# A change to a kernel

A Trainium2 kernel in raw Bass. Each change is traced through the code before it is run; then its result is given, and at the end why.

## The inputs

From the reference program:

~~~python
kernel_name = 'mk_flamingo_gated_d2_seqx_r8_b63ef2'
~~~

The reference program's inputs, by name, type and shape:

~~~text
x: float32 [8, 256, 256]
ctx_2048: float32 [8, 64, 256]
g_xattn: float32 [2]
g_ffn: float32 [2]
L0_xattn_Wq: float32 [256, 256]
L0_xattn_Wg: float32 [256, 256]
L0_xattn_bg: float32 [256]
L0_xattn_Wkv: float32 [512, 256]
L0_xattn_Wo: float32 [256, 256]
L0_ffn_router_w: float32 [8, 256]
L0_ffn_w_gate: float32 [8, 256, 176]
L0_ffn_w_up: float32 [8, 256, 176]
L0_ffn_w_down: float32 [8, 176, 256]
L0_ffn_sw_gate: float32 [256, 704]
L0_ffn_sw_up: float32 [256, 704]
L0_ffn_sw_down: float32 [704, 256]
L0_ffn_shared_gate_w: float32 [256]
L1_xattn_Wq: float32 [256, 256]
L1_xattn_bq: float32 [256]
L1_xattn_Wkv: float32 [256, 512]
L1_xattn_bkv: float32 [512]
L1_xattn_Wp: float32 [256, 256]
L1_xattn_bp: float32 [256]
L1_ffn_router_w: float32 [16, 256]
L1_ffn_gate_w: float32 [16, 176, 256]
L1_ffn_up_w: float32 [16, 176, 256]
L1_ffn_down_w: float32 [16, 256, 176]
L1_ffn_shared_gate_w: float32 [704, 256]
L1_ffn_shared_up_w: float32 [704, 256]
L1_ffn_shared_down_w: float32 [256, 704]
L1_ffn_se_gate_w: float32 [1, 256]
~~~

## The kernel

This version passes the check below. Parts that the changes do not touch are left out, as marked.

~~~python
from contextlib import ExitStack
import concourse.bass as bass
from concourse import mybir
F32 = mybir.dt.float32
F16 = mybir.dt.float16
I32 = mybir.dt.int32
U32 = mybir.dt.uint32
ACT = mybir.ActivationFunctionType
ALU = mybir.AluOpType
AX = mybir.AxisListType.X
P = 128
D = 256
# ... lines 13 to 23 left out
def gated_flamingo(nc, a, out):
    T = a["x"].shape[0]
    NT = T // P
# ... lines 27 to 40 left out
    TOPK = (2, 4)
    NG = tuple(((T * TOPK[l] + E[l] * (P - 1)) // P + 1) // 2 for l in range(2))
# ... lines 43 to 47 left out
    with ExitStack() as ctx:
# ... lines 49 to 121 left out
        bst2 = sb("bst2", [P, 2, 2, 16])
        tga = sb("tga", [P, 2])
        sgate = sb("sgate", [P, NT])
        best = sb("best", [P, NT, 8])
        expert_k = sb("expert_k", [P, NT, 8], U32)
        past_f = sb("past_f", [1, 2, 4])
        past_i = sb("past_i", [1, 2, 4], I32)
        past_seen = sb("past_seen", [1, 2, 4])
        texp = sb("texp", [1, max(NS)], I32)
        tile_e = sb("tile_e", [P, P], F16)
        texpf = sb("texpf", [P, max(NS)])
        phase = sem("phase")
        const_ready = sem("const_ready")
        ld_x = sem("ld_x"); ld_ctx = sem("ld_ctx"); ld_w0 = sem("ld_w0"); ld_w1 = sem("ld_w1")
        ld_small = sem("ld_small"); ld_rw = sem("ld_rw")
        hi_done = sem("hi_done"); lo_done = sem("lo_done")
        tg_ready = sem("tg_ready")
        stg_loaded = [sem(f"stg_loaded{i}") for i in range(4)]
        stg_split = [sem(f"stg_split{i}") for i in range(4)]
        shared_ready = [sem(f"shared_ready{l}") for l in range(2)]
        experts_ready = [sem(f"experts_ready{l}") for l in range(2)]
        shared_used = sem("shared_used"); experts_used = sem("experts_used")
        zeroed = [sem(f"zeroed{l}") for l in range(2)]
        stats_ready = sem("stats_ready"); rstd_ready = sem("rstd_ready")
        out_done = sem("out_done")
        block = ctx.enter_context(nc.Block())
        def steps(eng, total, unroll, lead, tail, fn):
            rounds = (total - lead - tail) // unroll
            for s in range(lead):
                fn(0, s)
            if rounds > 0:
                with eng.Fori(0, rounds) as i:
                    for s in range(unroll):
                        fn(i * unroll, lead + s)
            for s in range(lead + rounds * unroll, total):
                fn(0, s)
        def at_least(eng, s, base, n):
            if isinstance(base, int) and base + n <= 0:
                return
            assert isinstance(base, int) or n > 0, "a wait on a register's value has to be positive"
            if isinstance(s, Count):
                s, n = s.sem, n + s.start
            if isinstance(base, int):
                if base + n > 0:
                    eng.wait_ge(s, base + n)
            else:
                eng.wait_ge(s, base + n)
        def meet(eng, n):
            eng.drain().then_inc(phase, 1)
            eng.wait_ge(phase, 3 * n)
        brow32 = xnf[0:1, 0:3, :]
        w0f, w1f, ctxf = reg32[:, 0:2560], reg32[:, 2560:4608], reg32[:, 4608:5632]
        w0v = w0f.rearrange("p (c n) -> p c n", c=C)
        W0_PARTS = (slice(2 * D, 4 * D), slice(0, 2 * D), slice(4 * D, 5 * D))
        w1v = w1f.rearrange("p (c n) -> p c n", c=C)
        rwf = [reg32[:, 5632:5632 + C * 9], reg32[:, 5664:5664 + C * 17]]
        def inside(base, s, lo, hi):
            return not isinstance(base, int) or lo <= base + s < hi
        def bc(ap, n):
            return ap.unsqueeze(len(ap.shape)).broadcast_to(list(ap.shape) + [n])
        kv_ps = sem("kv_ps"); kv_parts = sem("kv_parts"); kv_k = sem("kv_k"); kv_kh = sem("kv_kh")
        kv_kl = sem("kv_kl"); sum_ps = sem("sum_ps"); sum_f = sem("sum_f"); sum_hi = sem("sum_hi")
        nm_ready = sem("nm_ready"); rows_ready = sem("rows_ready")
        a_xn = sem("a_xn"); a_xT = sem("a_xT"); a_xh = sem("a_xh"); a_xl = sem("a_xl"); a_qg = sem("a_qg")
        a_act = sem("a_act"); a_phi = sem("a_phi"); a_phih = sem("a_phih"); a_phil = sem("a_phil")
        a_nd = sem("a_nd"); a_og = sem("a_og"); a_ogT = sem("a_ogT"); a_ogh = sem("a_ogh")
        a_ogl = sem("a_ogl"); a_out = sem("a_out"); a_x = sem("a_x")
        la_e, la_r, la_phi, la_att, la_og = (low32[:, i] for i in range(5))
        la_t = (low32[:, 5], low32[:, 6])
        la_z = sm[:, 0:2, :]
        la_x = [(wkh[:, 2 * u], wkh[:, 2 * u + 1]) for u in range(2)]
        la_ph, la_pl, la_oh, la_ol = (wkh[:, 4 + i] for i in range(4))
        def stats(*tiles):
            nc.vector.drain()
            for n, t in enumerate(tiles):
                nc.vector.bn_stats(bst[:, n, :], x_sb[:, t, :])
            nc.vector.drain()
            for n, t in enumerate(tiles):
                nc.vector.bn_aggr(mv[:, t, :], bst[:, n, :])
        def stats_end(first, end):
# ... lines 202 to 208 stand in the diff
                for n, (i, j) in enumerate(HL):
                    last = nc.tensor.matmul(out_, lhs(i, c), rhs(j, c), start=(c == 0 and n == 0 and not begun),
                                            stop=(c == C - 1 and n == 2 and not more))
            return last
        def bias_row(out_, row):
            for h in range(2):
                last = nc.tensor.matmul(out_, ones_h[0:1, :], row[0:1, h, :], start=False, stop=(h == 1))
            return last
        KSH = SFULL + 1
        BLK = T // 512
        NSH = BLK * KSH
        HALF = KSH
        HR = 4
        def both(name, *first):
            s = sem(name)
            return Count(s, 0), Count(s, first[0])
        r_xn = both("r_xn", NT // 2)
        r_xT = both("r_xT", NT // 2)
        r_xh = both("r_xh", NT // 2)
        r_xl = both("r_xl", NT // 2)
        r_lg = both("r_lg", NT // 2)
        r_lgc = both("r_lgc", NT // 2)
        r_xd = both("r_xd", NT // 2)
        r_nm = both("r_nm", 1)
        r_shift = both("r_shift", 1)
        r_exp = both("r_exp", 1)
        r_sel = both("r_sel", 1)
        r_wd = both("r_wd", 1)
        r_count = both("r_count", 1)
        r_past = both("r_past", 1)
        r_texp = both("r_texp", 1)
        r_slots = both("r_slots", 1)
        r_rows = both("r_rows", TOPK[0])
        r_list = both("r_list", 1)
        r_numbers = both("r_numbers", 1)
        r_ids = both("r_ids", 1)
        r_place = both("r_place", 1)
        r_tiles = both("r_tiles", 1)
        stored = both("stored", 16 * (NT // 2))
        wstored = both("wstored", 32)
        s_gu = both("s_gu", NSH)
        s_silu = both("s_silu", NSH)
        s_h = both("s_h", NSH)
        s_hh = both("s_hh", NSH)
        s_hl = both("s_hl", NSH)
        s_d = both("s_d", NSH)
        s_accr = both("s_accr", BLK)
        e_xT = both("e_xT", NG[0])
        e_xh = both("e_xh", NG[0])
        e_xl = both("e_xl", NG[0])
        e_gu = both("e_gu", NG[0])
        e_silu = both("e_silu", NG[0])
        e_h = both("e_h", NG[0])
        e_hT = both("e_hT", NG[0])
        e_hh = both("e_hh", NG[0])
        e_hl = both("e_hl", NG[0])
        e_d = both("e_d", NG[0])
        e_y = both("e_y", NG[0])
        XR = 4
        CR = 4
        e_ld = list(zip(*(both(f"e_ld{u}", 32 * len(range(u, NG[0], XR))) for u in range(XR))))
        e_st = list(zip(*(both(f"e_st{u}", 16 * len(range(u, NG[0], 2))) for u in range(2))))
        c_ld, sum_ld = (list(w) for w in zip(*(both(f"c_ld{r}", 16 * TOPK[0] * NT // CR) for r in range(CR))))
        sum_ld += [Count(sem(f"sum_ld{r}"), 0) for r in range(CR, NT // 2)]
        high_ld = [Count(s.sem, s.start + 32 * len(range(u, NG[1], XR))) for u, s in enumerate(e_ld[1])]
        c_used = both("c_used", NT)
        xnf_flat = xnf[:, :, :].rearrange("p t d -> p (t d)")
        xg = [xnf_flat[:, 0:2 * XR * PK[l]].rearrange("p (r d) -> p r d", d=PK[l]) for l in range(2)]
        onehot_r = xnf_flat.bitcast(F16).rearrange("p (k r t) -> p k r t", k=4, t=NT)
        onehot_c = [w0_as_f32.bitcast(F16)[:, 0:TOPK[l] * NT * NS[l]].rearrange("p (k j t) -> p k j t", k=TOPK[l], t=NT)
                    for l in range(2)]
        numbers = [w.rearrange("p (r t) -> p r t", t=NT) for w in
                   (region[:, half - 5120:half - 5120 + P * NT], ctxT[:, :, :, :].rearrange("p h c n -> p (h c n)"))]
        yb = [w0_as_f32[:, 512 * u:512 * (u + 1)] for u in range(2)]
        expert_of = [w0_as_f32[:, 1024:1024 + NS[l] * E[l]].rearrange("p (j e) -> p j e", e=E[l]) for l in range(2)]
        stg_flat = stg[:, :, :].rearrange("p s n -> p (s n)")
        wqp32 = wqp[:, :, :, :].rearrange("p h c n -> p (h c n)").bitcast(F32)
        yr = [xnf_flat[:, r * 2 * D:(r + 1) * 2 * D].rearrange("p (k d) -> p k d", d=D) for r in range(CR)]
        y_sum = [w[:, n * D:(n + 1) * D] for w, tiles in ((stg_flat, 8), (wqp32, 4), (xnf_flat[:, 12 * D:16 * D], 4))
                 for n in range(tiles)]
        y_high = [reg32[:, t * D:(t + 1) * D] for t in range(NT)]
# ... lines 290 to 513 left out
                rows_dve(dve, l, s - CHOICES - 3)
            elif s == LIST_STEP[l] - 1:
                tiles_dve(dve, l)
            elif s == LIST_STEP[l]:
                list_dve(dve, l)
        def route_part_pe(pe, l, s):
            k_ = TOPK[l]
            if s == CHOICES + 1:
                counts_pe(pe, l)
            elif s == CHOICES + 3:
                tiles_pe(pe, l)
            elif CHOICES + 4 <= s < CHOICES + 4 + k_:
                list_pe(pe, l, s - CHOICES - 4)
        def table_dma(sp, l):
            for j in range(NT // 2):
                at_least(sp, r_xn[l], 0, j + 1)
                at_least(sp, r_xd[l], 0, j + 1)
                sp.dma_start(token_rows(xw[l], 2 * j, 2, slice(0, D)), xnf[:, 2 * j:2 * j + 2, :]).then_inc(stored[l].sem, 16)
            at_least(sp, r_wd[l], 0, 1)
            for i in range(2):
                t = i * NT // 2
                sp.dma_start(token_rows(xw[l], t, NT // 2, slice(D, PK[l])), ex[:, t:t + NT // 2, 0:E[l]])\
                    .then_inc(wstored[l].sem, 16)
        def zero_fill(sp, l):
            sp.dma_start(xw[l][T // 2:T // 2 + P, :], zero[:, 0:PK[l]]).then_inc(zeroed[l], 16)
        ZERO_PARTS = 16
        def zero_slots(sp, n):
            tiles = NS[1] // ZERO_PARTS
            sp.dma_start(ys[1][n * tiles * P:(n + 1) * tiles * P, :].rearrange("(n p) d -> n p d", p=P),
                         xw[1][T // 2:T // 2 + P, 0:D].unsqueeze(0).broadcast_to([tiles, P, D])).then_inc(table_zeroed, 16)
        def rows_dma(sp, l):
            for g in range(NG[l]):
                at_least(sp, e_y[l], 0, g + 1)
                sp.dma_start(ys[l][2 * g * P:(2 * g + 2) * P, :].rearrange("(n p) d -> p n d", p=P),
                             yb[g % 2].rearrange("p (n d) -> p n d", n=2)).then_inc(e_st[l][g % 2].sem, 16)
                if l == 0 and g % 3 == 1 and g // 3 < LOOP_ITEMS:
                    load_item(sp, FIRST_ITEMS + 4 + g // 3)
        def out_dma(sp):
            for t in range(NT):
                at_least(sp, c_used[1], 0, t + 1)
                at_least(sp, s_accr[1], 0, t // 4 + 1)
                sp.dma_start(out.rearrange("(t p) d -> t p d", p=P)[t], x_sb[:, t, :]).then_inc(out_done, 16)
        def ffn_pool(pl, l):
            def gather(g):
                at_least(pl, e_h[l], 0, g + 1 - XR)
                for n in range(2):
                    nc.gpsimd.indirect_dma_start(xg[l][:, 2 * (g % XR) + n, :], None, xw[l][:, :],
                                                 bass.IndirectOffsetOnAxis(ap=ids[:, 2 * g + n:2 * g + n + 1], axis=0))\
                        .then_inc(e_ld[l][g % XR].sem, 16)
            if l == 0:
                split_items(pl, 0, FIRST_ITEMS)
            at_least(pl, r_ids[l], 0, 1)
            at_least(pl, stored[l], 0, 16 * (NT // 2))
            at_least(pl, wstored[l], 0, 32)
            pl.wait_ge(zeroed[l], 16)
            for g in range(NG[l]):
                gather(g)
                n = g - 2
                if l == 0 and n >= 0 and n // 3 < LOOP_ITEMS:
                    split_part(pl, FIRST_ITEMS + n // 3, n % 3)
        def needed_rows(pl, end):
            at_least(pl, r_place[1], 0, 1)
            pl.wait_ge(past_ready, 1)
            past = [nc.gpsimd.value_load(past_i[0:1, u, end:end + 1], min_val=0, max_val=8 * NG[1] - 16) for u in range(2)]
            for u in range(2):
                at_least(pl, e_st[1][u], past[u], 16)
                nc.gpsimd.tensor_tensor(past_seen[:, u, end:end + 1], mhalf[0:1, 0:1], mhalf[0:1, 0:1], ALU.add)
        def stored_rows(pl, l):
            at_least(pl, r_place[l], 0, 1)
            for u in range(2):
                at_least(pl, e_st[l][u], 0, 16 * len(range(u, NG[l], 2)))
        def gather_rows(pl, t):
            r = t % CR
            at_least(pl, c_used[0], 0, t + 1 - CR)
            for k in range(TOPK[0]):
                nc.gpsimd.indirect_dma_start(yr[r][:, k, :], None, ys[0][:, :],
                                             bass.IndirectOffsetOnAxis(ap=place[:, k, t:t + 1], axis=0))\
                    .then_inc(c_ld[r].sem, 16)
        def gather_tile(pl, place_, k, t, done, add=False):
            nc.gpsimd.indirect_dma_start(place_[t], None, ys[1][:, :],
# ... lines 594 to 600 stand in the diff
            if t % 2 == 0:
                at_least(pl, sum_ld[t // 2], 0, 32)
# ... lines 603 to 613 stand in the diff
            for t in range(ROWS_AHEAD):
                write_low(pl, t)
            needed_rows(pl, 1)
            for t in range(ROWS_AHEAD, NT):
                add_low(pl, t - ROWS_AHEAD)
                write_low(pl, t)
            needed_rows(pl, 2)
# ... lines 621 to 630 stand in the diff
            return 6 if l == 1 and s // KSH % 2 else 4
        def sums_ahead(l):
            return 2 if l == 1 else 1
        LOW_AT = P // 2
        DOWN_PARTS = ((P, 0, 0, 0), (P, 0, 0, 1), (P, 1, 0, 0), (LOW_AT + EREM, 0, 1, 0), (LOW_AT + EREM, 0, 1, 1))
        def ffn_pe(pe, l):
            def shared_gate_up(s):
                u, k, b = s % 2, s % KSH, s // KSH
                at_least(pe, s_h[l], 0, s - 1)
                for h in range(2 if k < SFULL else 1):
                    last = mm3(PS[:, 2 * u + h, :], lambda i, c: sgu[:, i, c, (2 * k + h) * P:(2 * k + h + 1) * P],
                               lambda j, c: xnT[:, j, c, b * 512:(b + 1) * 512])
                last.then_inc(s_gu[l].sem, 1)
            def shared_down(s):
                k, v = s % KSH, s % HR
                at_least(pe, s_hl[l], 0, s + 1)
                if k == 0:
                    at_least(pe, s_accr[l], 0, s // KSH + 1 - sums_ahead(l))
                first = shared_sums(l, s)
                for i in range(4):
                    for n, (h, j) in enumerate(HL if k < SFULL else HL[:2]):
                        last = nc.tensor.matmul(PS[:, first + i // 2, i % 2 * D:(i % 2 + 1) * D],
                                                wkh[:, HR * h + v, i * P:(i + 1) * P],
                                                sdn[:, j, k, :], start=(k == 0 and n == 0 and i % 2 == 0),
                                                stop=(k == KSH - 1 and n == 1), skip_group_check=True)
                last.then_inc(s_d[l].sem, 1)
            at_least(pe, r_lgc[l], 0, NT // 2)
            pe.wait_ge(shared_ready[l], 1)
            for s in range(FIRST_STEPS[l]):
                route_part_pe(pe, l, s)
                if s < HALF:
                    shared_gate_up(s)
                if 2 <= s < HALF + 2:
                    shared_down(s - 2)
            pe.wait_ge(experts_ready[l], 1)
            at_least(pe, r_tiles[l], 0, 1)
            at_least(pe, s_h[l], 0, HALF)
            at_least(pe, s_accr[l], 0, HALF // KSH)
            at_least(pe, r_ids[l], 0, 1)
            def transposes(base, s):
                at_least(pe, e_ld[l][s % XR], base * 8, 32 * (s // XR + 1))
                for n in range(2):
                    for c in range(C):
                        last = nc.tensor.transpose(PS[:, 4 + s % 2, (2 * n + c) * P:(2 * n + c + 1) * P],
                                                   xg[l][:, 2 * (s % XR) + n, c * P:(c + 1) * P], idf[:, :])
                last.then_inc(e_xT[l].sem, 1)
            def experts(base, s):
                j = slice(2 * (base + s), 2 * (base + s) + 2) if isinstance(base, int) else bass.ds(base * 2 + 2 * s, 2)
                return nc.values_load_multi_w_load_instructions(
                    texp[0:1, j], [mybir.EngineType.PE], min_val=0, max_val=E[l] - 1,
                    skip_runtime_bounds_check_because="the table's entries are clamped to E - 1 where it is written")[1]
            def group(base, s):
                u = s % 2
                if inside(base, s, 0, NG[l] - 1):
                    transposes(base, s + 1)
                if inside(base, s, 0, NG[l]):
                    e = experts(base, s)
                    at_least(pe, e_xl[l], base, s + 1)
                    for n in range(2):
                        last = mm3(PS[:, 2 * u + n, 0:EG], lambda i, c: wkh[:, 2 * u + i, (2 * n + c) * P:(2 * n + c + 1) * P],
                                   lambda h, c: GU[l][:, bass.ds(e[n], 1), h, c, :].rearrange("p o n -> p (o n)"))
                    last.then_inc(e_gu[l].sem, 1)
                at_least(pe, e_hl[l], base, s - 1)
                if inside(base, s, 1, NG[l] + 1):
                    at_least(pe, e_h[l], base, s)
                    for n in range(2):
                        for c in range(C):
                            last = nc.tensor.transpose(PS[:, 6, (2 * c + n) * P:(2 * c + n + 1) * P],
                                                       wk1[:, 3 - u, n * EI + c * P:n * EI + (c + 1) * P], idf[:, :])
                    last.then_inc(e_hT[l].sem, 1)
                if inside(base, s, 2, NG[l] + 2):
                    e = experts(base, s - 2)
                    at_least(pe, e_y[l], base, s - 2)
                    for n in range(2):
                        for p, (r, i, c, h) in enumerate(DOWN_PARTS):
                            last = nc.tensor.matmul(PS[:, 7, n * D:(n + 1) * D],
                                                    wkh[0:r, 4 + 2 * u + i, (2 * c + n) * P:(2 * c + n + 1) * P],
                                                    DN[l][0:r, bass.ds(e[n], 1), h, c, :].rearrange("p o n -> p (o n)"),
                                                    start=(p == 0), stop=(p == len(DOWN_PARTS) - 1))
                    last.then_inc(e_d[l].sem, 1)
# ... lines 711 to 770 left out
        def ffn_dve(dve, l):
# ... lines 772 to 791 left out
            def combine_low(*tiles):
                dve.drain()
                for t in tiles:
                    at_least(dve, sum_ld[t // 2], 0, 64)
                    add_rows(t, y_sum)
            def combine_high(*tiles):
                dve.drain()
                for t in tiles:
                    of_four = range(t // 4 * 4, t // 4 * 4 + 4)
                    at_least(dve, high_ld[t // 4], 0, 16 * (4 + sum(1 for i in of_four if i not in OWN_LAST)))
                    last = add_rows(t, y_high)
                    if t not in OWN_LAST:
                        last.then_inc(c_used[1].sem, 1)
            def combine_last(*tiles):
                dve.drain()
                for t in tiles:
                    at_least(dve, sum_ld[t // 2], 0, 96)
# ... lines 809 to 868 left out
            for s in range(HALF, NSH + 3):
# ... lines 870 to 880 left out
                if l == 1 and 0 <= i - LOW_STEP < NT // 2:
                    combine_low(2 * (i - LOW_STEP), 2 * (i - LOW_STEP) + 1)
                if l == 1 and i >= HIGH_STEP and s < NSH + 2:
                    combine_high(2 * (i - HIGH_STEP), 2 * (i - HIGH_STEP) + 1)
                if l == 1 and s == NSH + 2:
                    combine_high(*range(2 * (i - HIGH_STEP), NT))
                    combine_last(*OWN_LAST)
# ... lines 888 to 1436 left out
        def split_on_pool(pl, slot, seen, cols, hi, lo, rows=P):
# ... lines 1438 to 1980 left out
~~~

## The check

Each version is built for the chip and then run in the instruction-level simulator with its race detector on. The run must end, and the outputs must be finite and agree with the reference within bounds. A version can fail by a data race, a semaphore race, a deadlock, NaN or inf, wrong values, a read of memory that it has not written, or a refusal by the build. The simulator fills memory that was never written with NaN and refuses most reads of bytes that still belong to an earlier tile.

## Change 1, to the kernel above

~~~diff
--- before.py
+++ after.py
@@ -202,7 +202,7 @@
             nc.vector.drain()
             nc.vector.tensor_scalar(ve[:, first:end], mv[:, first:end, 1], LN_EPS, None, ALU.add).then_inc(stats_ready, 1)
         EARLY = LATE = 4
-        LOW_STEP, HIGH_STEP = 8, 16
+        LOW_STEP, HIGH_STEP = 6, 14
         STATS_STEPS = (4, 8, 14)
         def mm3(out_, lhs, rhs, more=False, begun=False):
             for c in range(C):
@@ -594,7 +594,7 @@
                                          bass.IndirectOffsetOnAxis(ap=place[:, k, t:t + 1], axis=0),
                                          compute_op=ALU.add if add else ALU.bypass).then_inc(done.sem, 16)
         ROWS_AHEAD = 6
-        OWN_LAST = range(NT - ROWS_AHEAD, NT)
+        OWN_LAST = range(0, NT)
         def write_low(pl, t):
             gather_tile(pl, y_sum, 3, t, sum_ld[t // 2])
         def add_low(pl, t):
@@ -603,11 +603,9 @@
             gather_tile(pl, y_sum, 2, t, sum_ld[t // 2], add=True)
         def write_high(pl, t):
             gather_tile(pl, y_high, 1, t, high_ld[t // 4])
-        def add_high(pl, t):
-            if t % 4 == 0:
-                at_least(pl, high_ld[t // 4], 0, 64)
-            gather_tile(pl, y_high, 0, t, high_ld[t // 4], add=True)
         def write_last(pl, t):
+            if t % 2 == 0:
+                at_least(pl, sum_ld[t // 2], 0, 64)
             gather_tile(pl, y_last, 0, t, sum_ld[t // 2])
         def combine_rows(pl):
             needed_rows(pl, 0)
@@ -621,10 +619,9 @@
             for t in range(ROWS_AHEAD):
                 add_low(pl, NT - ROWS_AHEAD + t)
                 write_high(pl, t)
+            for t in range(ROWS_AHEAD, NT):
+                write_high(pl, t)
             needed_rows(pl, 3)
-            for t in range(ROWS_AHEAD, NT):
-                add_high(pl, t - ROWS_AHEAD)
-                write_high(pl, t)
             for t in OWN_LAST:
                 write_last(pl, t)
         def shared_sums(l, s):
~~~

### Trace

1. The hunks, in order:
   - `LOW_STEP, HIGH_STEP` go from 8, 16 to 6, 14 (DVE step indices).
   - `OWN_LAST` goes from the last six tiles to all NT tiles (`y_last`, `sum_ld`, `high_ld` counts, `c_used[1]`).
   - `add_high` is removed. `write_last` gains a wait for 64 on `sum_ld[t // 2]` at even t.
   - In `combine_rows`, `write_high` for t = 6 to NT-1 moves before `needed_rows(pl, 3)`, and `write_last` covers every tile.

2. The sizes: `y_sum` has 8+4+4 = 16 tiles, so NT = 16. `sum_ld` has CR = 4 entries and adds 4 more, so 8 pairs exist. `high_ld` has XR = 4 entries for four tiles each. No index leaves these lists at t = 15.

3. Does the `sum_ld` total still match? For pair 0, `write_low` gives 2×16 = 32, `add_low` gives 64 and `write_last` gives 96. `combine_last` waits for 96. Pairs 3 and 7 have the same sums. Formerly only pairs 5 to 7 reached 96; now all do, as `combine_last(*OWN_LAST)` needs.

4. Can the wait for 64 be met by `write_last` increments in place of `add_low` ones? `write_last` at t = 0 first waits for 64, when only the two writes and two adds of that pair have been issued. The Trainium skill ("DMA: Bandwidth & Descriptors") says intermediate semaphore values can mix two DMAs in flight, and that only the full count proves landing. Here 64 is the full count so far, so DVE's `at_least(dve, sum_ld[t // 2], 0, 64)` keeps its meaning. Odd t shares the pair's wait.

5. `high_ld`: the wait in `combine_high` becomes 16*(4+0) = 64. `write_high` for tiles 0..3 gives 4×16 = 64, and tiles 12..15 likewise. The 64-wait inside `add_high` ordered an accumulate after its write; no accumulate into `y_high` remains, so nothing else leaned on it.

6. Are the k = 1 rows in DRAM when `write_high` runs for t = 6..15? Tiles 0..5 already gather k = 1 after `needed_rows(pl, 2)`, and that threshold is per choice, not per tile. The k = 0 gather stays behind `needed_rows(pl, 3)`. Reads of `ys[1]` are covered.

7. Do the earlier writes to `y_high[6..15]` hit live bytes? They lie at reg32 columns 1536 to 4095. Layer-0 staging names the same columns (`w0f`, `w1f`), long before. Any layer-1 occupant is in left-out lines; tiles 0..5 of that buffer were already written at this point. Not fully decidable.

8. Is each choice added once? k = 3 and k = 2 go into `y_sum`, k = 1 into `y_high`, k = 0 into `y_last`. `combine_low`, `combine_high` and `combine_last` add the three. Tiles 0..9 formerly got k = 0 through `add_high` and now get it through `y_last`; none is lost or doubled.

9. `c_used[1]`: no tile signals in `combine_high` any more. The remainder of `combine_last` is left out; for former `OWN_LAST` tiles it had to supply the increments `out_dma` expects at t = 10..15. With all tiles it supplies 16, and `out_dma` merely starts later.

10. Do the earlier DVE steps deadlock? Expert `group` writes `PS[:, 2 * u + n]`, banks 0 to 3, the same as `shared_gate_up`; before the groups PE waits `s_h[l]` to HALF. This points to groups finishing before the tail `for s in range(HALF, NSH + 3)`, though the dispatch is left out. On that reading a wait at i = 6 depends only on Pool gathers, which do not wait on DVE's tail.

11. Tile range: low covers i = 6..13, tiles 0 to 15. High starts at i = 14. Does i reach 22 before the last step, giving tile 16? KSH is SFULL + 1, and SFULL is left out. With KSH = 6 and i = s - HALF, the last i is 20: i = 14..19 takes tiles 0..11, and the final step takes 12..15. Larger values cannot be excluded from the printed lines.

12. `y_last[t]` for t = 0..9 is new. Index 15 worked before, so a list must hold 16 entries. Its memory is left out, and so are the last readers of the bytes for tiles 0..9. All these writes follow `needed_rows(pl, 3)`, as before.

13. x_sb additions: each combine opens with `dve.drain()`, and the low and high steps remain disjoint. No new PSUM access appears.

14. The printed semaphore arithmetic and data choices close. The riskiest new access is the write of `y_last[0..9]`, ordered by `needed_rows(pl, 3)` and the new wait for 64 and consumed after 96; its storage is unseen. The forecast is a pass, with a race through an unseen alias as the main alternative.

Verdict before the run: it passes the check (chance of passing: 66 in 100).

### Result

The version passed the check. It also gave the right result on a Trainium2 chip.

## Why change 1 passed

A near version failed with a semaphore race:

~~~text
SemaphoreRace: DVE (I-7058) waits for semaphore $209 sum_ld5 >= 64, which can be met by Pool (I-2274) (incremented it to 48), Pool (I-2280) (incremented it to 64) and also by Pool (I-2400) (incremented it to 80), Pool (I-2403) (incremented it to 96): on hardware the wait may pass after either.
~~~

From that version to this one:

~~~diff
--- before.py
+++ after.py
@@ -605,4 +605,6 @@
             gather_tile(pl, y_high, 1, t, high_ld[t // 4])
         def write_last(pl, t):
+            if t % 2 == 0:
+                at_least(pl, sum_ld[t // 2], 0, 64)
             gather_tile(pl, y_last, 0, t, sum_ld[t // 2])
         def combine_rows(pl):
~~~

The easiest place to break was the count on `sum_ld[t // 2]`. Two `write_low` and two `add_low` gathers bring it to 64, DVE's `combine_low` waits for 64, and two `write_last` gathers bring it to 96. If a `write_last` is in flight with an `add_low` of its pair, early engine completions can fill the 64. `at_least(pl, sum_ld[t // 2], 0, 64)` at even t closes this.

The near version lacks those lines, and the message says just that: 64 reachable by the increments to 48 and 64, and also by those to 80 and 96. They are likely the adds and the `write_last` pair of tiles 10 and 11.

Why `sum_ld5` likely comes first: `add_low(14)` waits for both writes of pair 7, and `write_low(15)` was issued after `add_low(9)`. By the Trainium skill, software-generated DMAs post from all 16 engines with strongly ordered increments, so pairs 0 to 4 are covered. Pairs 5 to 7 are not. In the old kernel `add_high(0)` and `add_high(4)` waited for `write_high(3)` and `write_high(7)`, issued after `add_low(13)` and `add_low(15)`, which likely covered those pairs.

The deciding rule, one semaphore shared by DMAs in flight, is in the message and the DMA skill page.

The trace in hindsight. The forecast was right. Step 4 decided it: Pool reaches `write_last` of a pair only at 64, the full count issued until then, so the DVE wait keeps one meaning. Step 5 is false in "so nothing else leaned on it": the removed waits on `high_ld` also likely ordered the adds of pairs 5 to 7 before `write_last`, and the new wait replaces that. Steps 7, 9, 10, 11 and 12 rested on left-out lines, step 11 also on a guessed KSH. The pass settles in the simulator, and the correct chip result supports, the doubts over aliased storage, `c_used[1]`, deadlock and the tile range.

To carry over. When a change deletes a Pool wait between groups of DMAs that increment one semaphore, check whether that wait also kept a later group from filling an intermediate threshold another engine waits on, even if it named a different semaphore.
